# A change to a kernel

A Trainium2 kernel in raw Bass. Each change is traced through the code before it is run; then its result is given, and at the end why.

## The inputs

The reference program's inputs, by name, type and shape:

~~~text
L0_attn_x: float32 [16, 512, 128]
L0_attn_Wq: float32 [128, 128]
L0_attn_bq: float32 [128]
L0_attn_Wk: float32 [128, 128]
L0_attn_bk: float32 [128]
L0_attn_Wv: float32 [128, 128]
L0_attn_bv: float32 [128]
L0_attn_Wo: float32 [128, 128]
L0_attn_bo: float32 [128]
L0_attn_orf: float32 [32, 8]
L0_ffn_gate_W: float32 [128, 8]
L0_ffn_gate_b: float32 [8]
L0_ffn_W1: float32 [8, 128, 512]
L0_ffn_b1: float32 [8, 512]
L0_ffn_W2: float32 [8, 512, 128]
L0_ffn_b2: float32 [8, 128]
L0_c: float32 [16, 128]
L0_wmod: float32 [128, 768]
~~~

## The kernel

This version passes the check below. Parts that the changes do not touch are left out, as marked.

~~~python
from contextlib import ExitStack
import numpy as np
import concourse.bass as bass
from concourse import mybir
F32 = mybir.dt.float32
BF16 = mybir.dt.bfloat16
I32 = mybir.dt.int32
ACT = mybir.ActivationFunctionType
ALU = mybir.AluOpType
AX = mybir.AxisListType
B, L, D = 16, 512, 128
NH, DH, M = 16, 8, 32
E, DFF = 8, 512
P = 128
LT = L // P
NT = B * LT
NC = NH * M // P
CW = D // NC
FC = DFF // P
NBLK = NT + E
U = 8
R4 = 4
PITCH = NT * P + P
PADROW = E * PITCH
H2, X2, GT, ID, PW = 0, D, 2 * D, 3 * D, 3 * D + 8
NOROW = 1 << 20
FEPS = 1e-6
LNEPS = 1e-5
GMIN = 0.25
WB2, WB1 = DFF, DFF + D
WB = WB1 + FC
KP = P + 2
ROWS = 4
GA, SB, CB, GB = range(ROWS)
W_KA, W_KB, W_QA, W_QB, W_V, W_O = (i * P for i in range(6))
W_ORF = 6 * P
W_GATE = W_ORF + 2 * P
W_BIAS = W_GATE + CW
W_CT = W_BIAS + 4
W_END = W_CT + B
C_ID, C_MASK, C_TRI, C_NORM = 0, P, 2 * P, 3 * P
C_PREF = C_NORM + 2 * P
C_LIST = C_PREF + E
C_BLK = C_LIST + E
C_NUM = C_BLK + NBLK
C_PAD = C_NUM + LT
C_END = C_PAD + 1
R_BV, R_BO, R_GB = 0, D, 2 * D
R_END = R_GB + E
class Batch:
    def __init__(self, i, r):
        self.i, self.r = i, r
        self.v, self.half, self.par = 2 * i + r, i + r // 2, r % 2
    def __add__(self, n):
        return Batch(self.i, self.r + n)
def over_batches(eng, batch):
    batch(Batch(0, 0), first=True)
    batch(Batch(0, 1), second=True)
    batch(Batch(0, 2))
    with eng.Fori(1, B // 2 - 2) as i:
        batch(Batch(i, 1))
        batch(Batch(i, 2))
    batch(Batch(B // 2 - 2, 1))
    batch(Batch(B // 2 - 2, 2), ahead=False)
    batch(Batch(B // 2 - 1, 1), ahead=False, last=True)
class Steps:
    def __init__(self, eng, sem, base):
        self.eng, self.sem, self.base, self.n = eng, sem, base, 0
    def mark(self, instruction):
        instruction.then_inc(self.sem, 1)
        self.n += 1
    def wait(self):
        self.eng.wait_ge(self.sem, self.base + self.n)
def build(nc, x, weights, consts, rows, wmod, firsts, w2, out):
    lists = nc.dram_tensor("experts_lists", [PADROW + P, PW], F32).ap()
    mods = nc.dram_tensor("modulation_rows", [B, ROWS * D], F32).ap()
    with ExitStack() as ctx:
        def sb(name, shape, dt=F32):
            return ctx.enter_context(nc.sbuf_tensor(name, shape, dt))
        def pb(name):
            return ctx.enter_context(nc.psum_tensor(name, [P, 512], F32))
        def sem(name):
            return ctx.enter_context(nc.semaphore(name))
# ... lines 84 to 86 left out
        csb = sb("csb", [P, C_END])
# ... lines 88 to 91 left out
        ones32 = sb("ones32", [P, CW])
# ... lines 93 to 121 left out
        oT = sb("oT", [P, L])
        wo = sb("wo", [P, D])
        bog = sb("bog", [P, D])
        pay = [sb(f"pay{n}", [P, LT, PW]) for n in range(2)]
# ... lines 126 to 128 left out
        ones_bf = sb("ones_bf", [P, P], BF16)
# ... lines 130 to 133 left out
        seen = sb("seen", [P, E], BF16)
# ... lines 135 to 139 left out
        cnt_i = sb("cnt_i", [P, E], I32)
        cnt_b = sb("cnt_b", [P, E], I32)
        nblk = sb("nblk", [P, E])
        endblk = sb("endblk", [P, E])
        blk_ge = sb("blk_ge", [P, NBLK, E])
        blk_f = sb("blk_f", [P, NBLK])
        blk_r = sb("blk_r", [P, NBLK])
        blk_e = sb("blk_e", [P, NBLK], I32)
        blk_row = sb("blk_row", [P, NBLK], I32)
        xin = [sb(f"xin{u}", [P, PW]) for u in range(U)]
        xT = [sb(f"xT{u}", [P, P]) for u in range(2)]
        firsts_c = [sb(f"firsts_c{u}", [P, WB]) for u in range(R4)]
        g = [qf[:, u, :] for u in range(R4)]
        yb = [sb(f"yb{u}", [P, D]) for u in range(R4)]
        ids = [sb(f"ids{u}", [P, 1], I32) for u in range(R4)]
        F = [pb("ps_feat0"), pb("ps_feat1")]
        KV, G = pb("ps_kv"), pb("ps_den")
        H, I = pb("ps_out"), pb("ps_gate")
        PJ = [pb("ps_proj0"), pb("ps_proj1")]
        HID = [F[0], F[1], KV, G]
        XT = [H, I]
        Y = PJ
        ident = csb[:, C_ID:C_ID + P]
        mask = csb[:, C_MASK:C_MASK + P]
# ... lines 164 to 208 left out
        s_oT = sem("oT_ready")
# ... lines 210 to 220 left out
        s_lgT = sem("gateT_ready")
        s_lgt = sem("gate_transposed")
        s_rt = sem("routing_step")
        s_oh = sem("onehot_ready")
        s_rank = sem("rank_products")
        s_seen = sem("seen_updated")
        s_slot = sem("slots_ready")
        s_scat = [sem("rows_scattered_even"), sem("rows_scattered_odd")]
        s_end = sem("table_step")
        s_cnt = sem("count_product")
        s_cnti = sem("counts_ready")
        s_blk = sem("block_table_ready")
        s_xin = [sem(f"block_in{u}") for u in range(U)]
        s_bt = sem("block_transposed")
        s_bT = sem("block_T_ready")
# ... lines 236 to 238 left out
        s_y = sem("result_product")
        s_yb = sem("result_ready")
        s_yst = sem("result_step")
        s_yout = [sem(f"result_out{u}") for u in range(R4)]
        block = ctx.enter_context(nc.Block())
        def apart(eng):
            eng.wait_ge(s_w, 16)
        def snapped(eng, value):
            return value if isinstance(value, int) else eng.snap(value)
        @block.sync
        def _(sp):
# ... lines 250 to 265 left out
            with sp.Fori(1, B // 2) as i:
                for parity in range(2):
                    sp.wait_ge(s_x[parity], 16 * i)
                    load_x(2 * i + parity, parity)
            sp.dma_start(firsts_sb[:], firsts).then_inc(s_w1, 16)
            sp.dma_start(w2sb[:, :].rearrange("p (e c d) -> p e c d", e=E, c=FC),
                         w2.rearrange("e (c p) d -> p e c d", p=P)).then_inc(s_w2, 16)
            sp.wait_ge(s_pset, 5)
            sp.dma_start(lists[PADROW:PADROW + P, :], padding[:]).then_inc(s_pad, 16)
            sp.wait_ge(s_cnti, 1)
            for e in range(E):
                count = sp.value_load(cnt_i[0:1, e:e + 1], min_val=0, max_val=NT * P)
                sp.dma_start(lists[bass.ds(count + e * PITCH, P), :], padding[:]).then_inc(s_pad, 16)
            def load_block(k, u):
                row = sp.value_load(blk_row[0:1, bass.ds(k, 1)], min_val=0, max_val=PADROW)
                sp.dma_start(xin[u][:], lists[bass.ds(row, P), :]).then_inc(s_xin[u], 16)
            for n in range(2):
                sp.wait_ge(s_scat[n], 16 * LT * B // 2)
            sp.wait_ge(s_pad, 16 * (E + 1))
            sp.wait_ge(s_blk, 1)
            for u in range(U):
                load_block(u, u)
            with sp.Fori(0, NBLK // U - 1) as i:
                for u in range(U):
                    sp.wait_ge(s_yb, i * U + (u + 1))
                    load_block(i * U + (U + u), u)
        @block.gpsimd
        def _(pool):
            g_ = nc.gpsimd
            g_.memset(mhalf[:], -0.5).then_inc(s_pset, 1)
            g_.memset(padding[:], 0.0).then_inc(s_pset, 1)
            for n in range(2):
                g_.memset(pay[n][:, :, ID:PW], 0.0).then_inc(s_pset, 1)
            def rstd(b, which):
                ve, out_, ready, done = ((ve1, rstd1, s_var1, s_rstd1), (ve2, rstd2, s_var2, s_rstd2))[which]
                pool.wait_ge(ready, b.v + 1)
                g_.tensor_tensor(out_[:], ve[:], mhalf[:], ALU.pow).then_inc(done, 1)
# ... lines 303 to 318 left out
            def experts_input(b):
                h2 = pay[b.par][:, :, H2:H2 + D]
                apart(pool)
                pool.wait_ge(s_xn2, b.v + 1)
                g_.tensor_tensor(h2, xn2[:], modb[:, bass.ds(b.v, 1), CB, :].to_broadcast([P, LT, D]), ALU.mult)\
                    .then_inc(s_h2m, 1)
                apart(pool)
                pool.wait_ge(s_h2m, b.v + 1)
                g_.tensor_tensor(h2, h2, modb[:, bass.ds(b.v, 1), SB, :].to_broadcast([P, LT, D]), ALU.add)\
                    .then_inc(s_h2, 1)
            def scatter(b):
                value = snapped(pool, b.v + 1)
                apart(pool)
                pool.wait_ge(s_slot, value)
                pool.wait_ge(s_gb, value)
                for t in range(LT):
                    g_.indirect_dma_start(out=lists, in_=pay[b.par][:, t, :], in_offset=None,
                                          out_offset=bass.IndirectOffsetOnAxis(ap=slot[b.par][:, t:t + 1], axis=0))\
                        .then_inc(s_scat[b.par], 16)
            def batch(b, first=False, second=False, last=False, ahead=True):
                if first:
                    pool.wait_ge(s_r, 16)
                    pool.wait_ge(s_mb, 16)
                gated(b, first)
                if not first:
                    rstd(b + -1, 1)
                    experts_input(b + -1)
                if not first and not second:
                    scatter(b + -2)
                if ahead:
                    rstd(b + 2, 0)
            rstd(Batch(0, 0), 0)
            rstd(Batch(0, 1), 0)
            over_batches(pool, batch)
            end = Batch(0, B)
            rstd(end + -1, 1)
            experts_input(end + -1)
            scatter(end + -2)
            scatter(end + -1)
            rows_out = out.rearrange("b l d -> (b l) d")
            last_row = pool.to_reg(B * L - 1)
            def store(k, u):
                value = pool.to_reg(2 * k + 2)
                apart(pool)
                pool.wait_ge(s_yst, value)
                y = yb[u % R4]
                g_.tensor_tensor(y[:], y[:], xin[u][:, X2:X2 + D], ALU.add).then_inc(s_yb, 1)
                value = pool.to_reg(k + 1)
                apart(pool)
                pool.wait_ge(s_yb, value)
                g_.indirect_dma_start(out=rows_out, in_=yb[u % R4][:], in_offset=None,
                                      out_offset=bass.IndirectOffsetOnAxis(ap=ids[u % R4][:, 0:1], axis=0),
                                      bounds_check=last_row, oob_is_err=False).then_inc(s_yout[u % R4], 16)
            with pool.Fori(0, NBLK // U) as i:
                for u in range(U):
                    store(i * U + u, u)
            for u in range(R4):
                pool.wait_ge(s_yout[u], 16 * NBLK // R4)
        @block.scalar
        def _(act):
            a = nc.scalar
            act.wait_ge(s_w, 16)
            a.activation(silu[:, 0, :], wsb[:, W_CT:W_CT + B], ACT.Exp, scale=-1.0).then_inc(s_silue, 1)
            def squares(b, i):
# ... lines 383 to 385 left out
            def values(b, i):
                a.activation(stack[i][0:64, :], PJ[i % 2][0:64, :], ACT.Identity,
                             bias=wsb[0:64, W_BIAS + i:W_BIAS + i + 1]).then_inc(s_qv, 1)
            def feature(b, j):
                act.wait_ge(s_feat, 2 * NC * b.v + j + 1)
                src = F[j % 2][:, :]
                if j < LT:
                    dst, src = kf[:, j, :, 0:P], src.rearrange("p (c m) -> p c m", c=NC)
                else:
                    dst = qf[:, j - LT, :]
                a.activation(dst, src, ACT.Exp).then_inc(s_exp, 1)
            def h2T_copy(b):
                act.wait_ge(s_h2t, b.v + 1)
                a.activation(h2T[:], I[:], ACT.Copy).then_inc(s_h2T, 1)
            def gate_rows(b):
                if not (isinstance(b.half, int) and b.half == 0):
                    value = snapped(act, 16 * LT * b.half)
                    apart(act)
                    act.wait_ge(s_scat[b.par], value)
                a.activation(pay[b.par][:, :, GT:GT + D],
                             modb[:, bass.ds(b.v, 1), GB, :].to_broadcast([P, LT, D]), ACT.Copy).then_inc(s_gb, 1)
# ... lines 407 to 431 left out
                    values(Batch(0, 0), n)
            over_batches(act, batch)
            end = Batch(0, B)
            h2T_copy(end + -1)
            gate_rows(end + -1)
            def copy_xT(k, u):
                act.wait_ge(s_bt, k + 1)
                a.activation(xT[u % 2][:], XT[u % 2][:, 0:P], ACT.Copy).then_inc(s_bT, 1)
            def turn(i, last=False):
                for u in range(U):
                    if not (last and u == U - 1):
                        copy_xT(i * U + (u + 1), u + 1)
                    act.wait_ge(s_hid, i * U + (u + 1))
                    for c in range(FC):
                        ins = a.activation(g[u % R4][:, c * P:(c + 1) * P], HID[u % R4][:, c * P:(c + 1) * P],
                                           ACT.Gelu, bias=firsts_c[u % R4][:, WB1 + c:WB1 + c + 1])
                    ins.then_inc(s_gelu, 1)
            act.wait_ge(s_blk, 1)
            copy_xT(0, 0)
            with act.Fori(0, NBLK // U - 1) as i:
                turn(i)
            turn(NBLK // U - 1, last=True)
        @block.vector
        def _(dve):
# ... lines 456 to 518 left out
            def normalise(b, which, first=False):
                mv, rstd, xn, rdy, done = ((mv1, rstd1, xn1, s_rstd1, s_xn1), (mv2, rstd2, xn2, s_rstd2, s_xn2))[which]
                dve.wait_ge(rdy, b.v + 1)
                if not first:
                    dve.wait_ge(s_h2m if which else s_t1, b.v)
                for t in range(LT):
                    ins = v.tensor_scalar(xn[:, t, :], ln_row(b, which, t), mv[:, t, 0:1], rstd[:, t:t + 1],
                                          ALU.subtract, ALU.mult)
                ins.then_inc(done, 1)
# ... lines 528 to 531 left out
            def values(b, i):
                dve.wait_ge(s_proj, 5 * b.v + i + 1)
                v.tensor_scalar(stack[i][0:64, :], PJ[i % 2][0:64, :], wsb[0:64, W_BIAS + i:W_BIAS + i + 1], None,
                                ALU.add).then_inc(s_kval, 1)
# ... lines 536 to 549 left out
            def attention(b):
# ... lines 551 to 553 left out
                dve.wait_ge(s_num, b.v + 1)
                v.scalar_tensor_tensor(out=oT[:], in0=KV[:], scalar=kveps[:, 0:1], in1=rden[:],
                                       op0=ALU.add, op1=ALU.mult).then_inc(s_oT, 1)
            def residual(b):
                dve.wait_ge(s_op, b.v + 1)
                dve.wait_ge(s_xb, b.v + 1)
                if not (isinstance(b.half, int) and b.half == 0):
                    dve.wait_ge(s_scat[b.par], 16 * LT * b.half)
                v.tensor_tensor(pay[b.par][:, :, X2:X2 + D], H[:, :].rearrange("p (t d) -> p t d", t=LT),
                                xall[:, bass.ds(b.v * LT, LT), :], ALU.add).then_inc(s_x2, 1)
            def second_stats(b):
                value = snapped(dve, b.v + 1)
                apart(dve)
                dve.wait_ge(s_x2, value)
                stats(b, 1)
            def gateT(b):
                dve.wait_ge(s_lg, b.v + 1)
                v.tensor_copy(lgT[:], I[:, 0:P]).then_inc(s_lgT, 1)
# ... lines 572 to 588 left out
            def slots(b):
# ... lines 590 to 597 left out
                s.mark(v.tensor_tensor(rk[:], rk[:], oh[:], ALU.mult))
                s.wait()
                v.tensor_scalar(num[:], num[:], float(L), None, ALU.add)
                s.mark(v.tensor_reduce(out=slot_f[:], in_=rk[:], op=ALU.add, axis=AX.X))
                s.wait()
                v.tensor_copy(slot[b.par][:], slot_f[:]).then_inc(s_slot, 1)
            def batch(b, first=False, second=False, last=False, ahead=True):
                v_values(b)
                if not last:
                    normalise(b + 1, 0)
                if not first and not second:
                    experts(b + -2)
                if not first:
                    residual(b + -1)
                if not first:
                    second_stats(b + -1)
                if not last:
                    modulate(b + 1)
                if not first:
                    normalise(b + -1, 1, first=second)
                kv_values(b, first)
                if not first and not second:
                    slots(b + -2)
                if not last:
                    values(b + 1, 0)
# ... lines 623 to 635 left out
            values(start, 1)
            dve.wait_ge(s_r, 16)
            over_batches(dve, batch)
            experts(end + -2)
            residual(end + -1)
            second_stats(end + -1)
            normalise(end + -1, 1)
            slots(end + -2)
            gateT(end + -1)
            experts(end + -1)
            slots(end + -1)
            s = Steps(dve, s_end, 0)
            dve.wait_ge(s_cnt, 1)
            v.tensor_copy(cnt_i[:], F[0][:, 0:E]).then_inc(s_cnti, 1)
            s.mark(v.tensor_scalar(nblk[:], F[0][:, 0:E], float(P - 1), None, ALU.add))
            s.wait()
            s.mark(v.tensor_copy(cnt_b[:], nblk[:]))
            s.wait()
            s.mark(v.tensor_scalar(cnt_b[:], cnt_b[:], P.bit_length() - 1, None, ALU.arith_shift_right))
            s.wait()
            s.mark(v.tensor_copy(nblk[:], cnt_b[:]))
            s.wait()
            s.mark(v.tensor_tensor_scan(out=endblk[:], data0=ones32[:, 0:E], data1=nblk[:], initial=0.0,
                                        op0=ALU.mult, op1=ALU.add))
            s.wait()
            numbers = csb[:, C_BLK:C_BLK + NBLK]
            s.mark(v.tensor_tensor(blk_ge[:], numbers.unsqueeze(2).to_broadcast([P, NBLK, E]),
                                   endblk[:, :].unsqueeze(1).to_broadcast([P, NBLK, E]), ALU.is_ge))
            s.wait()
            s.mark(v.tensor_reduce(out=blk_f[:], in_=blk_ge[:], op=ALU.add, axis=AX.X))
            s.wait()
            s.mark(v.tensor_tensor(blk_ge[:], blk_ge[:], nblk[:, :].unsqueeze(1).to_broadcast([P, NBLK, E]), ALU.mult))
            s.wait()
            s.mark(v.tensor_reduce(out=blk_r[:], in_=blk_ge[:], op=ALU.add, axis=AX.X))
            s.wait()
            s.mark(v.scalar_tensor_tensor(out=blk_r[:], in0=blk_r[:], scalar=-1.0, in1=numbers,
                                          op0=ALU.mult, op1=ALU.add))
            s.wait()
            s.mark(v.scalar_tensor_tensor(out=blk_r[:], in0=blk_f[:], scalar=float(PITCH // P), in1=blk_r[:],
                                          op0=ALU.mult, op1=ALU.add))
            s.wait()
            v.tensor_scalar(blk_f[:], blk_f[:], float(E - 1), None, ALU.min)
            s.mark(v.tensor_scalar(blk_r[:], blk_r[:], float(P), float(PADROW), ALU.mult, ALU.min))
            s.wait()
            v.tensor_copy(blk_e[:], blk_f[:])
            v.tensor_copy(blk_row[:], blk_r[:]).then_inc(s_blk, 1)
            dve.wait_ge(s_blk, 1)
            dve.wait_ge(s_w1, 16)
            def expert_of(k):
                return dve.value_load(blk_e[0:1, bass.ds(k, 1)], min_val=0, max_val=E - 1)
            def copy_firsts(i, u):
                k = i * U + u
                e = expert_of(k)
                if not (isinstance(k, int) and k < R4):
                    apart(dve)
                    dve.wait_ge(s_yst, 2 * k - (2 * R4 - 1))
                v.tensor_copy(firsts_c[u % R4][:], firsts_sb[:, bass.ds(e * WB, WB)]).then_inc(s_fc, 1)
            def gated_result(i, u):
                k = i * U + u
                y, ring = yb[u % R4], u % R4
                dve.wait_ge(s_y, k + 1)
                if not (isinstance(k, int) and k < R4):
                    dve.wait_ge(s_yout[ring], 16 * (i * (U // R4) + u // R4))
                v.tensor_tensor(y[:], Y[u % 2][:, 0:D], firsts_c[ring][:, WB2:WB2 + D], ALU.add).then_inc(s_yst, 1)
                v.tensor_copy(ids[ring][:], xin[u % U][:, ID:ID + 1].bitcast(I32))
                dve.wait_ge(s_yst, 2 * k + 1)
                v.tensor_tensor(y[:], y[:], xin[u % U][:, GT:GT + D], ALU.mult).then_inc(s_yst, 1)
            def turn(i, first=False, last=False):
                for u in range(U):
                    if not (first and u < 2):
                        gated_result(i, u - 2)
                    if not (last and u >= U - 2):
                        copy_firsts(i, u + 2)
            copy_firsts(0, 0)
            copy_firsts(0, 1)
            turn(0, first=True)
            with dve.Fori(1, NBLK // U - 1) as i:
                turn(i)
            turn(NBLK // U - 1, last=True)
            for u in range(2):
                gated_result(NBLK // U - 1, U - 2 + u)
        @block.tensor
        def _(pe):
            mm, tr = nc.tensor.matmul, nc.tensor.transpose
# ... lines 720 to 796 left out
                    ins = mm(KV[c * CW:(c + 1) * CW, :], kvm[:, c * CW:(c + 1) * CW], qf[:, c, :],
                             start=True, stop=True)
                ins.then_inc(s_num, 1)
            def out_project(b, last=False):
                pe.wait_ge(s_oT, b.v + 1)
                pe.wait_ge(s_wo, b.v + 1)
                if not last:
                    pe.wait_ge(s_hT, b.v + 2)
                for t in range(LT):
                    ins = mm(H[:, t * P:(t + 1) * P], oT[:, t * P:(t + 1) * P], wo[:], start=True, stop=True)
                ins.then_inc(s_op, 1)
            def transpose_h2(b, first=False):
                pe.wait_ge(s_h2, b.v + 1)
                if not first:
                    pe.wait_ge(s_slot, b.v)
                for t in range(LT):
                    ins = tr(I[:, t * P:(t + 1) * P], pay[b.par][:, t, H2:H2 + D], ident)
                ins.then_inc(s_h2t, 1)
            def gate(b):
                pe.wait_ge(s_h2T, b.v + 1)
                for t in range(LT):
                    ins = mm(I[t * CW:(t + 1) * CW, 0:P], wsb[:, W_GATE:W_GATE + CW], h2T[:, t * P:(t + 1) * P],
                             start=True, stop=True)
                ins.then_inc(s_lg, 1)
            def gate_transpose(b):
                pe.wait_ge(s_lgT, b.v + 1)
                tr(I[:, P:2 * P], lgT[:], ident).then_inc(s_lgt, 1)
            def rank(b, first=False):
                pe.wait_ge(s_oh, b.v + 1)
                if not first:
                    pe.wait_ge(s_seen, b.v)
                out_ = I[:, 2 * P:2 * P + LT * E].rearrange("p (t e) -> p t e", t=LT)
                mm(out_, tri[:], oh[:], start=True, stop=False)
                for t in range(1, LT):
                    mm(out_[:, t:LT, :], ones_bf[:], oh[:, 0:LT - t, :], start=False, stop=False)
                mm(out_, ones_bf[:], seen[:, :].unsqueeze(1).to_broadcast([P, LT, E]), start=False, stop=True)\
                    .then_inc(s_rank, 1)
            def batch(b, first=False, second=False, last=False, ahead=True):
                feature(b, 0, first)
                feature(b, 1, first)
                project(b, 4)
                if not first and not second:
                    gate_transpose(b + -2)
                if not first:
                    out_project(b + -1)
                for j in range(2, LT + 2):
                    feature(b, j)
                if not last:
                    transpose_xn(b + 1, first)
                kv_product(b, first)
                if not first and not second:
                    rank(b + -2, first=isinstance(b.v, int) and b.v == 2)
                feature(b, LT + 2)
                feature(b, LT + 3)
                if not last:
                    project(b + 1, 0)
# ... lines 853 to 868 left out
            for i in range(4):
                project(start, i, first=True)
            over_batches(pe, batch)
            gate_transpose(end + -2)
            out_project(end + -1, last=True)
            rank(end + -2)
            transpose_h2(end + -1)
            gate(end + -1)
            gate_transpose(end + -1)
            rank(end + -1)
            pe.wait_ge(s_seen, B)
            mm(F[0][:, 0:E], ones_bf[:], seen[:], start=True, stop=True).then_inc(s_cnt, 1)
            pe.wait_ge(s_blk, 1)
            pe.wait_ge(s_w2, 16)
            def transpose_block(k, u, loads):
                pe.wait_ge(s_xin[u % U], 16 * loads)
                tr(XT[u % 2][:, 0:P], xin[u % U][:, H2:H2 + D], ident).then_inc(s_bt, 1)
            def hidden(k, u):
                pe.wait_ge(s_fc, k + 1)
                pe.wait_ge(s_bT, k + 1)
                for c in range(FC):
                    ins = mm(HID[u % R4][:, c * P:(c + 1) * P], firsts_c[u % R4][:, c * P:(c + 1) * P], xT[u % 2][:],
                             start=True, stop=True)
                ins.then_inc(s_hid, 1)
# ... lines 893 to 898 left out
                    ins = mm(Y[u % 2][:, 0:D], g[u % R4][:, c * P:(c + 1) * P], w2sb[:, bass.ds(e * DFF + c * D, D)],
                             start=(c == 0), stop=(c == FC - 1))
                ins.then_inc(s_y, 1)
            def turn(i, first=False, last=False):
                for u in range(U):
                    k = i * U + u
                    if not (last and u == U - 1):
                        transpose_block(k + 1, u + 1, i + 1 + (u + 1) // U)
                    hidden(k, u)
                    if not (first and u < 2):
                        second(k - 2, (u - 2) % U, early=first and u < 4)
            transpose_block(0, 0, 1)
            turn(0, first=True)
            with pe.Fori(1, NBLK // U - 1) as i:
                turn(i)
            turn(NBLK // U - 1, last=True)
            for u in range(2):
                second(NBLK - 2 + u, U - 2 + u)
def program(nc, ins, outs):
    build(nc, *ins, *outs)
_OUT = (B, L, D)
def _constants():
# ... lines 921 to 927 left out
        c[64 + r, C_NORM + head * M:C_NORM + (head + 1) * M] = -1.0 / (2.0 * DH ** 0.5)
    c[:, C_PREF:C_PREF + E] = np.arange(E, 0, -1)
    c[:, C_LIST:C_LIST + E] = np.arange(E) * PITCH
    c[:, C_BLK:C_BLK + NBLK] = np.arange(NBLK)
    c[:, C_NUM:C_NUM + LT] = p[:, None] * LT + np.arange(LT)
    c[:, C_PAD] = NOROW + p
    return c
def kernel(L0_attn_x, L0_attn_Wq, L0_attn_bq, L0_attn_Wk, L0_attn_bk, L0_attn_Wv, L0_attn_bv, L0_attn_Wo,
           L0_attn_bo, L0_attn_orf, L0_ffn_gate_W, L0_ffn_gate_b, L0_ffn_W1, L0_ffn_b1, L0_ffn_W2, L0_ffn_b2,
           L0_c, L0_wmod):
# ... lines 938 to 962 left out
    ins = {"x": a(L0_attn_x), "weights": w, "consts": _constants(), "rows": rows, "wmod": a(L0_wmod),
           "firsts": firsts.reshape(P, E * WB),
           "w2": a(L0_ffn_W2)}
    nc = bacc.Bacc("TRN2", target_bir_lowering=False, num_devices=1)
    arrays = {f"in_{n}": np.ascontiguousarray(v) for n, v in ins.items()}
    aps = [nc.dram_tensor(n, v.shape, mybir.dt.from_np(v.dtype), kind="ExternalInput").ap()
           for n, v in arrays.items()]
    out = nc.dram_tensor("out", _OUT, F32, kind="ExternalOutput").ap()
# ... lines 971 to 974 left out
~~~

## The check

Each version is built for the chip and then run in the instruction-level simulator with its race detector on. The run must end, and the outputs must be finite and agree with the reference within bounds. A version can fail by a data race, a semaphore race, a deadlock, NaN or inf, wrong values, a read of memory that it has not written, or a refusal by the build. The simulator fills memory that was never written with NaN and refuses most reads of bytes that still belong to an earlier tile. The race detector takes semaphore waits and drains, with what follows from them, as order. Queue order serves between TensorE's matmuls and transposes, except in the row-tile case below; on another engine it does not order a compute instruction's write after an earlier compute instruction's read, whatever the distance. It also counts as data races, when nothing orders them, two engines on one PSUM bank and 32-partition quadrant, reads included; two matmuls from different row tiles of one tiling mode into one bank and quadrant; and two Pool instructions in which different Q7 cores both read or both write the same 16 partitions, the cores being counted from each operand's start partition. A wait on an engine's compute instruction covers its earlier compute instructions. Most reads of SBUF or PSUM bytes last written under another tensor's name are refused, padding included.

## Change 1, to the kernel above

~~~diff
--- before.py
+++ after.py
@@ -20,6 +20,8 @@
 NBLK = NT + E
 U = 8
 R4 = 4
+KNOWN = B - 3
+EARLY = (KNOWN * L - E * (P - 1) + P - 1) // P // U * U
 PITCH = NT * P + P
 PADROW = E * PITCH
 H2, X2, GT, ID, PW = 0, D, 2 * D, 3 * D, 3 * D + 8
@@ -41,10 +43,10 @@
 C_ID, C_MASK, C_TRI, C_NORM = 0, P, 2 * P, 3 * P
 C_PREF = C_NORM + 2 * P
 C_LIST = C_PREF + E
-C_BLK = C_LIST + E
-C_NUM = C_BLK + NBLK
+C_NUM = C_LIST + E
 C_PAD = C_NUM + LT
-C_END = C_PAD + 1
+C_P = C_PAD + 1
+C_END = C_P + 1
 R_BV, R_BO, R_GB = 0, D, 2 * D
 R_END = R_GB + E
 class Batch:
@@ -141,23 +143,24 @@
         cnt_b = sb("cnt_b", [P, E], I32)
         nblk = sb("nblk", [P, E])
         endblk = sb("endblk", [P, E])
-        blk_ge = sb("blk_ge", [P, NBLK, E])
-        blk_f = sb("blk_f", [P, NBLK])
-        blk_r = sb("blk_r", [P, NBLK])
+        done = sb("done", [P, E + 1])
+        jump = sb("jump", [P, E])
+        tab = sb("tab", [P, 2])
+        tmp = sb("tmp", [P, 2, E])
         blk_e = sb("blk_e", [P, NBLK], I32)
         blk_row = sb("blk_row", [P, NBLK], I32)
         xin = [sb(f"xin{u}", [P, PW]) for u in range(U)]
         xT = [sb(f"xT{u}", [P, P]) for u in range(2)]
         firsts_c = [sb(f"firsts_c{u}", [P, WB]) for u in range(R4)]
         g = [qf[:, u, :] for u in range(R4)]
-        yb = [sb(f"yb{u}", [P, D]) for u in range(R4)]
-        ids = [sb(f"ids{u}", [P, 1], I32) for u in range(R4)]
+        yb = [sb(f"yb{u}", [P, D]) for u in range(U)]
+        ids = [sb(f"ids{u}", [P, 1], I32) for u in range(U)]
         F = [pb("ps_feat0"), pb("ps_feat1")]
         KV, G = pb("ps_kv"), pb("ps_den")
         H, I = pb("ps_out"), pb("ps_gate")
         PJ = [pb("ps_proj0"), pb("ps_proj1")]
         HID = [F[0], F[1], KV, G]
-        XT = [H, I]
+        XT = H
         Y = PJ
         ident = csb[:, C_ID:C_ID + P]
         mask = csb[:, C_MASK:C_MASK + P]
@@ -228,6 +231,8 @@
         s_scat = [sem("rows_scattered_even"), sem("rows_scattered_odd")]
         s_end = sem("table_step")
         s_cnt = sem("count_product")
+        s_tab = sem("table_columns")
+        s_tabT = sem("table_transposed")
         s_cnti = sem("counts_ready")
         s_blk = sem("block_table_ready")
         s_xin = [sem(f"block_in{u}") for u in range(U)]
@@ -239,7 +244,7 @@
         s_y = sem("result_product")
         s_yb = sem("result_ready")
         s_yst = sem("result_step")
-        s_yout = [sem(f"result_out{u}") for u in range(R4)]
+        s_yout = [sem(f"result_out{u}") for u in range(U)]
         block = ctx.enter_context(nc.Block())
         def apart(eng):
             eng.wait_ge(s_w, 16)
@@ -272,23 +277,29 @@
                          w2.rearrange("e (c p) d -> p e c d", p=P)).then_inc(s_w2, 16)
             sp.wait_ge(s_pset, 5)
             sp.dma_start(lists[PADROW:PADROW + P, :], padding[:]).then_inc(s_pad, 16)
+            def load_block(k, u):
+                row = sp.value_load(blk_row[0:1, bass.ds(k, 1)], min_val=0, max_val=PADROW)
+                sp.dma_start(xin[u][:], lists[bass.ds(row, P), :]).then_inc(s_xin[u], 16)
+            def load_turns(start, stop):
+                with sp.Fori(start, stop) as i:
+                    for u in range(U):
+                        sp.wait_ge(s_yb, i * U + (u + 1))
+                        load_block(i * U + (U + u), u)
+            for n in range(2):
+                sp.wait_ge(s_scat[n], 16 * LT * ((KNOWN + 1 - n) // 2))
+            sp.wait_ge(s_blk, 1)
+            for u in range(U):
+                load_block(u, u)
+            load_turns(0, EARLY // U - 1)
             sp.wait_ge(s_cnti, 1)
             for e in range(E):
                 count = sp.value_load(cnt_i[0:1, e:e + 1], min_val=0, max_val=NT * P)
                 sp.dma_start(lists[bass.ds(count + e * PITCH, P), :], padding[:]).then_inc(s_pad, 16)
-            def load_block(k, u):
-                row = sp.value_load(blk_row[0:1, bass.ds(k, 1)], min_val=0, max_val=PADROW)
-                sp.dma_start(xin[u][:], lists[bass.ds(row, P), :]).then_inc(s_xin[u], 16)
             for n in range(2):
                 sp.wait_ge(s_scat[n], 16 * LT * B // 2)
             sp.wait_ge(s_pad, 16 * (E + 1))
-            sp.wait_ge(s_blk, 1)
-            for u in range(U):
-                load_block(u, u)
-            with sp.Fori(0, NBLK // U - 1) as i:
-                for u in range(U):
-                    sp.wait_ge(s_yb, i * U + (u + 1))
-                    load_block(i * U + (U + u), u)
+            sp.wait_ge(s_blk, 2)
+            load_turns(EARLY // U - 1, NBLK // U - 1)
         @block.gpsimd
         def _(pool):
             g_ = nc.gpsimd
@@ -326,12 +337,12 @@
                 pool.wait_ge(s_h2m, b.v + 1)
                 g_.tensor_tensor(h2, h2, modb[:, bass.ds(b.v, 1), SB, :].to_broadcast([P, LT, D]), ALU.add)\
                     .then_inc(s_h2, 1)
-            def scatter(b):
+            def scatter(b, tiles=range(LT)):
                 value = snapped(pool, b.v + 1)
                 apart(pool)
                 pool.wait_ge(s_slot, value)
                 pool.wait_ge(s_gb, value)
-                for t in range(LT):
+                for t in tiles:
                     g_.indirect_dma_start(out=lists, in_=pay[b.par][:, t, :], in_offset=None,
                                           out_offset=bass.IndirectOffsetOnAxis(ap=slot[b.par][:, t:t + 1], axis=0))\
                         .then_inc(s_scat[b.par], 16)
@@ -351,29 +362,28 @@
             rstd(Batch(0, 1), 0)
             over_batches(pool, batch)
             end = Batch(0, B)
-            rstd(end + -1, 1)
-            experts_input(end + -1)
             scatter(end + -2)
-            scatter(end + -1)
             rows_out = out.rearrange("b l d -> (b l) d")
             last_row = pool.to_reg(B * L - 1)
             def store(k, u):
-                value = pool.to_reg(2 * k + 2)
-                apart(pool)
-                pool.wait_ge(s_yst, value)
-                y = yb[u % R4]
-                g_.tensor_tensor(y[:], y[:], xin[u][:, X2:X2 + D], ALU.add).then_inc(s_yb, 1)
                 value = pool.to_reg(k + 1)
                 apart(pool)
                 pool.wait_ge(s_yb, value)
-                g_.indirect_dma_start(out=rows_out, in_=yb[u % R4][:], in_offset=None,
-                                      out_offset=bass.IndirectOffsetOnAxis(ap=ids[u % R4][:, 0:1], axis=0),
-                                      bounds_check=last_row, oob_is_err=False).then_inc(s_yout[u % R4], 16)
-            with pool.Fori(0, NBLK // U) as i:
+                g_.indirect_dma_start(out=rows_out, in_=yb[u][:], in_offset=None,
+                                      out_offset=bass.IndirectOffsetOnAxis(ap=ids[u][:, 0:1], axis=0),
+                                      bounds_check=last_row, oob_is_err=False).then_inc(s_yout[u], 16)
+            between = {1: lambda: rstd(end + -1, 1), 3: lambda: experts_input(end + -1)}
+            for t in range(LT):
+                between[U - 1 + t] = lambda t=t: scatter(end + -1, [t])
+            for k in range(2 * U):
+                store(k, k % U)
+                if k in between:
+                    between[k]()
+            with pool.Fori(2, NBLK // U) as i:
                 for u in range(U):
                     store(i * U + u, u)
-            for u in range(R4):
-                pool.wait_ge(s_yout[u], 16 * NBLK // R4)
+            for u in range(U):
+                pool.wait_ge(s_yout[u], 16 * NBLK // U)
         @block.scalar
         def _(act):
             a = nc.scalar
@@ -432,12 +442,10 @@
                     values(Batch(0, 0), n)
             over_batches(act, batch)
             end = Batch(0, B)
-            h2T_copy(end + -1)
-            gate_rows(end + -1)
             def copy_xT(k, u):
                 act.wait_ge(s_bt, k + 1)
-                a.activation(xT[u % 2][:], XT[u % 2][:, 0:P], ACT.Copy).then_inc(s_bT, 1)
-            def turn(i, last=False):
+                a.activation(xT[u % 2][:], XT[:, 0:P], ACT.Copy).then_inc(s_bT, 1)
+            def turn(i, last=False, between={}):
                 for u in range(U):
                     if not (last and u == U - 1):
                         copy_xT(i * U + (u + 1), u + 1)
@@ -446,9 +454,11 @@
                         ins = a.activation(g[u % R4][:, c * P:(c + 1) * P], HID[u % R4][:, c * P:(c + 1) * P],
                                            ACT.Gelu, bias=firsts_c[u % R4][:, WB1 + c:WB1 + c + 1])
                     ins.then_inc(s_gelu, 1)
-            act.wait_ge(s_blk, 1)
+                    for step in between.get(u, []):
+                        step()
             copy_xT(0, 0)
-            with act.Fori(0, NBLK // U - 1) as i:
+            turn(0, between={6: [lambda: h2T_copy(end + -1), lambda: gate_rows(end + -1)]})
+            with act.Fori(1, NBLK // U - 1) as i:
                 turn(i)
             turn(NBLK // U - 1, last=True)
         @block.vector
@@ -554,12 +564,12 @@
                 dve.wait_ge(s_num, b.v + 1)
                 v.scalar_tensor_tensor(out=oT[:], in0=KV[:], scalar=kveps[:, 0:1], in1=rden[:],
                                        op0=ALU.add, op1=ALU.mult).then_inc(s_oT, 1)
-            def residual(b):
+            def residual(b, bank=H):
                 dve.wait_ge(s_op, b.v + 1)
                 dve.wait_ge(s_xb, b.v + 1)
                 if not (isinstance(b.half, int) and b.half == 0):
                     dve.wait_ge(s_scat[b.par], 16 * LT * b.half)
-                v.tensor_tensor(pay[b.par][:, :, X2:X2 + D], H[:, :].rearrange("p (t d) -> p t d", t=LT),
+                v.tensor_tensor(pay[b.par][:, :, X2:X2 + D], bank[:, :].rearrange("p (t d) -> p t d", t=LT),
                                 xall[:, bass.ds(b.v * LT, LT), :], ALU.add).then_inc(s_x2, 1)
             def second_stats(b):
                 value = snapped(dve, b.v + 1)
@@ -601,12 +611,70 @@
                 s.mark(v.tensor_reduce(out=slot_f[:], in_=rk[:], op=ALU.add, axis=AX.X))
                 s.wait()
                 v.tensor_copy(slot[b.par][:], slot_f[:]).then_inc(s_slot, 1)
+            def table(part):
+                s = Steps(dve, s_end, steps[0])
+                counts = I[:, 2 * P + LT * E:2 * P + LT * E + E]
+                dve.wait_ge(s_cnt, part + 1)
+                if part == 0:
+                    s.mark(v.tensor_copy(cnt_b[:], counts))
+                else:
+                    v.tensor_copy(cnt_i[:], counts).then_inc(s_cnti, 1)
+                    s.mark(v.tensor_scalar(nblk[:], counts, float(P - 1), None, ALU.add))
+                    s.wait()
+                    s.mark(v.tensor_copy(cnt_b[:], nblk[:]))
+                s.wait()
+                s.mark(v.tensor_scalar(cnt_b[:], cnt_b[:], P.bit_length() - 1, None, ALU.arith_shift_right))
+                s.wait()
+                s.mark(v.tensor_copy(nblk[:], cnt_b[:]))
+                s.wait()
+                if part == 0:
+                    s.mark(v.memset(done[:], 0.0))
+                    s.wait()
+                s.mark(v.tensor_tensor(nblk[:], nblk[:], done[:, 0:E], ALU.subtract))
+                s.wait()
+                v.scalar_tensor_tensor(out=jump[:], in0=nblk[:], scalar=-1.0, in1=done[:, 1:E + 1],
+                                       op0=ALU.mult, op1=ALU.add)
+                s.mark(v.tensor_tensor_scan(out=endblk[:], data0=ones32[:, 0:E], data1=nblk[:], initial=0.0,
+                                            op0=ALU.mult, op1=ALU.add))
+                s.wait()
+                s.mark(v.tensor_tensor(jump[:], jump[:], done[:, 0:E], ALU.subtract))
+                s.wait()
+                s.mark(v.tensor_scalar(jump[:], jump[:], float(PITCH // P), None, ALU.add))
+                s.wait()
+                number = csb[:, C_P:C_P + 1]
+                v.scalar_tensor_tensor(out=tmp[:, 0, :], in0=endblk[:], scalar=number, in1=ones32[:, 0:E],
+                                       op0=ALU.is_le, op1=ALU.mult, accum_out=tab[:, 0:1])
+                s.mark(v.scalar_tensor_tensor(out=tmp[:, 1, :], in0=endblk[:], scalar=number, in1=jump[:],
+                                              op0=ALU.is_le, op1=ALU.mult, accum_out=tab[:, 1:2]))
+                s.wait()
+                v.tensor_scalar(tab[:, 0:1], tab[:, 0:1], float(E - 1), None, ALU.min)
+                s.mark(v.tensor_scalar(tab[:, 1:2], tab[:, 1:2], number, done[:, 0:1], ALU.add, ALU.add))
+                s.wait()
+                v.tensor_scalar(tab[:, 1:2], tab[:, 1:2], float(P), float(PADROW), ALU.mult, ALU.min)\
+                    .then_inc(s_tab, 1)
+                if part == 0:
+                    s.mark(v.tensor_scalar(endblk[:], endblk[:], float(EARLY), None, ALU.min))
+                    dve.wait_ge(s_tab, 1)
+                    s.wait()
+                    v.tensor_copy(done[:, 0:1], endblk[:, 0:1])
+                    s.mark(v.tensor_tensor(done[:, 1:E], endblk[:, 1:E], endblk[:, 0:E - 1], ALU.subtract))
+                    s.wait()
+                steps[0] += s.n
+            def table_rows(part):
+                at, n = (0, EARLY) if part == 0 else (EARLY, NBLK - EARLY)
+                dve.wait_ge(s_tabT, part + 1)
+                v.tensor_copy(blk_e[0:1, at:at + n], I[0:1, 0:n])
+                v.tensor_copy(blk_row[0:1, at:at + n], I[0:1, P:P + n]).then_inc(s_blk, 1)
+                dve.wait_ge(s_blk, part + 1)
+            steps = [0]
             def batch(b, first=False, second=False, last=False, ahead=True):
                 v_values(b)
                 if not last:
                     normalise(b + 1, 0)
                 if not first and not second:
                     experts(b + -2)
+                if last:
+                    table(0)
                 if not first:
                     residual(b + -1)
                 if not first:
@@ -616,6 +684,8 @@
                 if not first:
                     normalise(b + -1, 1, first=second)
                 kv_values(b, first)
+                if last:
+                    table_rows(0)
                 if not first and not second:
                     slots(b + -2)
                 if not last:
@@ -636,50 +706,6 @@
             values(start, 1)
             dve.wait_ge(s_r, 16)
             over_batches(dve, batch)
-            experts(end + -2)
-            residual(end + -1)
-            second_stats(end + -1)
-            normalise(end + -1, 1)
-            slots(end + -2)
-            gateT(end + -1)
-            experts(end + -1)
-            slots(end + -1)
-            s = Steps(dve, s_end, 0)
-            dve.wait_ge(s_cnt, 1)
-            v.tensor_copy(cnt_i[:], F[0][:, 0:E]).then_inc(s_cnti, 1)
-            s.mark(v.tensor_scalar(nblk[:], F[0][:, 0:E], float(P - 1), None, ALU.add))
-            s.wait()
-            s.mark(v.tensor_copy(cnt_b[:], nblk[:]))
-            s.wait()
-            s.mark(v.tensor_scalar(cnt_b[:], cnt_b[:], P.bit_length() - 1, None, ALU.arith_shift_right))
-            s.wait()
-            s.mark(v.tensor_copy(nblk[:], cnt_b[:]))
-            s.wait()
-            s.mark(v.tensor_tensor_scan(out=endblk[:], data0=ones32[:, 0:E], data1=nblk[:], initial=0.0,
-                                        op0=ALU.mult, op1=ALU.add))
-            s.wait()
-            numbers = csb[:, C_BLK:C_BLK + NBLK]
-            s.mark(v.tensor_tensor(blk_ge[:], numbers.unsqueeze(2).to_broadcast([P, NBLK, E]),
-                                   endblk[:, :].unsqueeze(1).to_broadcast([P, NBLK, E]), ALU.is_ge))
-            s.wait()
-            s.mark(v.tensor_reduce(out=blk_f[:], in_=blk_ge[:], op=ALU.add, axis=AX.X))
-            s.wait()
-            s.mark(v.tensor_tensor(blk_ge[:], blk_ge[:], nblk[:, :].unsqueeze(1).to_broadcast([P, NBLK, E]), ALU.mult))
-            s.wait()
-            s.mark(v.tensor_reduce(out=blk_r[:], in_=blk_ge[:], op=ALU.add, axis=AX.X))
-            s.wait()
-            s.mark(v.scalar_tensor_tensor(out=blk_r[:], in0=blk_r[:], scalar=-1.0, in1=numbers,
-                                          op0=ALU.mult, op1=ALU.add))
-            s.wait()
-            s.mark(v.scalar_tensor_tensor(out=blk_r[:], in0=blk_f[:], scalar=float(PITCH // P), in1=blk_r[:],
-                                          op0=ALU.mult, op1=ALU.add))
-            s.wait()
-            v.tensor_scalar(blk_f[:], blk_f[:], float(E - 1), None, ALU.min)
-            s.mark(v.tensor_scalar(blk_r[:], blk_r[:], float(P), float(PADROW), ALU.mult, ALU.min))
-            s.wait()
-            v.tensor_copy(blk_e[:], blk_f[:])
-            v.tensor_copy(blk_row[:], blk_r[:]).then_inc(s_blk, 1)
-            dve.wait_ge(s_blk, 1)
             dve.wait_ge(s_w1, 16)
             def expert_of(k):
                 return dve.value_load(blk_e[0:1, bass.ds(k, 1)], min_val=0, max_val=E - 1)
@@ -690,30 +716,45 @@
                     apart(dve)
                     dve.wait_ge(s_yst, 2 * k - (2 * R4 - 1))
                 v.tensor_copy(firsts_c[u % R4][:], firsts_sb[:, bass.ds(e * WB, WB)]).then_inc(s_fc, 1)
-            def gated_result(i, u):
+            def result(i, u):
                 k = i * U + u
-                y, ring = yb[u % R4], u % R4
+                y, token = yb[u % U], ids[u % U]
                 dve.wait_ge(s_y, k + 1)
-                if not (isinstance(k, int) and k < R4):
-                    dve.wait_ge(s_yout[ring], 16 * (i * (U // R4) + u // R4))
-                v.tensor_tensor(y[:], Y[u % 2][:, 0:D], firsts_c[ring][:, WB2:WB2 + D], ALU.add).then_inc(s_yst, 1)
-                v.tensor_copy(ids[ring][:], xin[u % U][:, ID:ID + 1].bitcast(I32))
+                if not (isinstance(k, int) and k < U):
+                    dve.wait_ge(s_yout[u % U], 16 * (i + u // U))
+                v.tensor_tensor(y[:], Y[u % 2][:, 0:D], firsts_c[u % R4][:, WB2:WB2 + D], ALU.add).then_inc(s_yst, 1)
+                v.tensor_copy(token[:], xin[u % U][:, ID:ID + 1].bitcast(I32))
                 dve.wait_ge(s_yst, 2 * k + 1)
                 v.tensor_tensor(y[:], y[:], xin[u % U][:, GT:GT + D], ALU.mult).then_inc(s_yst, 1)
-            def turn(i, first=False, last=False):
+                dve.wait_ge(s_yst, 2 * k + 2)
+                v.tensor_tensor(y[:], y[:], xin[u % U][:, X2:X2 + D], ALU.add).then_inc(s_yb, 1)
+            def turn(i, first=False, last=False, between={}):
                 for u in range(U):
                     if not (first and u < 2):
-                        gated_result(i, u - 2)
+                        result(i, u - 2)
                     if not (last and u >= U - 2):
                         copy_firsts(i, u + 2)
+                    for step in between.get(u, []):
+                        step()
             copy_firsts(0, 0)
             copy_firsts(0, 1)
-            turn(0, first=True)
-            with dve.Fori(1, NBLK // U - 1) as i:
+            turn(0, first=True, between={
+                0: [lambda: experts(end + -2)],
+                1: [lambda: slots(end + -2)],
+                2: [lambda: residual(end + -1, bank=I)],
+                3: [lambda: second_stats(end + -1)],
+                5: [lambda: normalise(end + -1, 1)],
+                7: [lambda: gateT(end + -1)]})
+            turn(1, between={
+                0: [lambda: experts(end + -1)],
+                1: [lambda: slots(end + -1)],
+                3: [lambda: table(1)],
+                5: [lambda: table_rows(1)]})
+            with dve.Fori(2, NBLK // U - 1) as i:
                 turn(i)
             turn(NBLK // U - 1, last=True)
             for u in range(2):
-                gated_result(NBLK // U - 1, U - 2 + u)
+                result(NBLK // U - 1, U - 2 + u)
         @block.tensor
         def _(pe):
             mm, tr = nc.tensor.matmul, nc.tensor.transpose
@@ -797,13 +838,15 @@
                     ins = mm(KV[c * CW:(c + 1) * CW, :], kvm[:, c * CW:(c + 1) * CW], qf[:, c, :],
                              start=True, stop=True)
                 ins.then_inc(s_num, 1)
-            def out_project(b, last=False):
+            def out_project(b, last=False, bank=H):
                 pe.wait_ge(s_oT, b.v + 1)
                 pe.wait_ge(s_wo, b.v + 1)
-                if not last:
+                if last:
+                    pe.wait_ge(s_slot, B - 1)
+                else:
                     pe.wait_ge(s_hT, b.v + 2)
                 for t in range(LT):
-                    ins = mm(H[:, t * P:(t + 1) * P], oT[:, t * P:(t + 1) * P], wo[:], start=True, stop=True)
+                    ins = mm(bank[:, t * P:(t + 1) * P], oT[:, t * P:(t + 1) * P], wo[:], start=True, stop=True)
                 ins.then_inc(s_op, 1)
             def transpose_h2(b, first=False):
                 pe.wait_ge(s_h2, b.v + 1)
@@ -831,12 +874,23 @@
                     mm(out_[:, t:LT, :], ones_bf[:], oh[:, 0:LT - t, :], start=False, stop=False)
                 mm(out_, ones_bf[:], seen[:, :].unsqueeze(1).to_broadcast([P, LT, E]), start=False, stop=True)\
                     .then_inc(s_rank, 1)
+            def count(part):
+                pe.wait_ge(s_seen, B if part else KNOWN)
+                mm(I[:, 2 * P + LT * E:2 * P + LT * E + E], ones_bf[:], seen[:], start=True, stop=True)\
+                    .then_inc(s_cnt, 1)
+            def table_transpose(part):
+                pe.wait_ge(s_tab, part + 1)
+                for n in range(2):
+                    ins = tr(I[0:1, n * P:(n + 1) * P], tab[:, n:n + 1], ident)
+                ins.then_inc(s_tabT, 1)
             def batch(b, first=False, second=False, last=False, ahead=True):
                 feature(b, 0, first)
                 feature(b, 1, first)
                 project(b, 4)
                 if not first and not second:
                     gate_transpose(b + -2)
+                if last:
+                    count(0)
                 if not first:
                     out_project(b + -1)
                 for j in range(2, LT + 2):
@@ -846,6 +900,8 @@
                 kv_product(b, first)
                 if not first and not second:
                     rank(b + -2, first=isinstance(b.v, int) and b.v == 2)
+                if last:
+                    table_transpose(0)
                 feature(b, LT + 2)
                 feature(b, LT + 3)
                 if not last:
@@ -869,20 +925,11 @@
             for i in range(4):
                 project(start, i, first=True)
             over_batches(pe, batch)
-            gate_transpose(end + -2)
-            out_project(end + -1, last=True)
-            rank(end + -2)
-            transpose_h2(end + -1)
-            gate(end + -1)
-            gate_transpose(end + -1)
-            rank(end + -1)
-            pe.wait_ge(s_seen, B)
-            mm(F[0][:, 0:E], ones_bf[:], seen[:], start=True, stop=True).then_inc(s_cnt, 1)
             pe.wait_ge(s_blk, 1)
             pe.wait_ge(s_w2, 16)
             def transpose_block(k, u, loads):
                 pe.wait_ge(s_xin[u % U], 16 * loads)
-                tr(XT[u % 2][:, 0:P], xin[u % U][:, H2:H2 + D], ident).then_inc(s_bt, 1)
+                tr(XT[:, 0:P], xin[u % U][:, H2:H2 + D], ident).then_inc(s_bt, 1)
             def hidden(k, u):
                 pe.wait_ge(s_fc, k + 1)
                 pe.wait_ge(s_bT, k + 1)
@@ -899,17 +946,32 @@
                     ins = mm(Y[u % 2][:, 0:D], g[u % R4][:, c * P:(c + 1) * P], w2sb[:, bass.ds(e * DFF + c * D, D)],
                              start=(c == 0), stop=(c == FC - 1))
                 ins.then_inc(s_y, 1)
-            def turn(i, first=False, last=False):
+            def turn(i, first=False, last=False, between={}):
                 for u in range(U):
                     k = i * U + u
+                    if first and u == 2:
+                        pe.wait_ge(s_oT, B)
+                    hidden(k, u)
                     if not (last and u == U - 1):
                         transpose_block(k + 1, u + 1, i + 1 + (u + 1) // U)
-                    hidden(k, u)
                     if not (first and u < 2):
                         second(k - 2, (u - 2) % U, early=first and u < 4)
+                    for step in between.get(u, []):
+                        step()
             transpose_block(0, 0, 1)
-            turn(0, first=True)
-            with pe.Fori(1, NBLK // U - 1) as i:
+            turn(0, first=True, between={
+                0: [lambda: gate_transpose(end + -2)],
+                1: [lambda: rank(end + -2)],
+                2: [lambda: out_project(end + -1, last=True, bank=I)],
+                6: [lambda: transpose_h2(end + -1)],
+                7: [lambda: gate(end + -1)]})
+            turn(1, between={
+                0: [lambda: gate_transpose(end + -1)],
+                1: [lambda: rank(end + -1)],
+                2: [lambda: count(1)],
+                4: [lambda: table_transpose(1)]})
+            pe.wait_ge(s_blk, 2)
+            with pe.Fori(2, NBLK // U - 1) as i:
                 turn(i)
             turn(NBLK // U - 1, last=True)
             for u in range(2):
@@ -928,9 +990,9 @@
         c[64 + r, C_NORM + head * M:C_NORM + (head + 1) * M] = -1.0 / (2.0 * DH ** 0.5)
     c[:, C_PREF:C_PREF + E] = np.arange(E, 0, -1)
     c[:, C_LIST:C_LIST + E] = np.arange(E) * PITCH
-    c[:, C_BLK:C_BLK + NBLK] = np.arange(NBLK)
     c[:, C_NUM:C_NUM + LT] = p[:, None] * LT + np.arange(LT)
     c[:, C_PAD] = NOROW + p
+    c[:, C_P] = p
     return c
 def kernel(L0_attn_x, L0_attn_Wq, L0_attn_bq, L0_attn_Wk, L0_attn_bk, L0_attn_Wv, L0_attn_bv, L0_attn_Wo,
            L0_attn_bo, L0_attn_orf, L0_ffn_gate_W, L0_ffn_gate_b, L0_ffn_W1, L0_ffn_b1, L0_ffn_W2, L0_ffn_b2,
~~~

### Trace

1. Hunks in order.
- Constants: `KNOWN` = 13, `EARLY` = (6656 − 1016 + 127)//128//8·8 = 45//8·8 = 40; `C_BLK` goes, `C_P` comes.
- Buffers: `done`, `jump`, `tab`, `tmp` replace `blk_ge/f/r`; `yb`, `ids` grow to 8; `XT` becomes bank `H` alone.
- Semaphores: `s_tab`, `s_tabT` are new; `s_yout` grows to 8.
- SP: 40 blocks load after `s_scat` 448/384 and `s_blk` 1; the rest load after padding and `s_blk` 2.
- Pool: `scatter` takes tiles; the `X2` add leaves `store`; batch 15's work moves between stores.
- ACT: `copy_xT` reads `H`; `h2T_copy(15)` and `gate_rows(15)` move into turn 0; the `s_blk` wait goes.
- DVE: `residual` takes a bank; `table` and `table_rows` read `I`; the old tail goes; `result` increments `s_yb`.
- PE: `out_project` takes a bank; `count` and `table_transpose` write `I`; `hidden` now precedes `transpose_block`; the tail moves into turns 0 and 1.
- `_constants`: column `C_P` = p.

2. Left out, among others: `experts`, the head of `slots`, `kv_product`, `feature`, `second`, and the ends of DVE's and PE's `batch`. Their roles are taken only as far as the printed semaphore counts force them.

3. New operands. `tr(I[0:1, n*P:(n+1)*P], tab[:, n:n+1], ident)` turns [128,1] into [1,128] in fp32. `count` writes columns 288 to 295 of `I`, inside the bank. The pointer scalars `number` and `done[:, 0:1]` are both fp32. Each new DVE instruction has at most one PSUM input. SBUF gains 4·512 B of `yb` and loses 2304 B of `blk_ge`. `done` is memset in part 0 and waited on before the subtract. `tab` is written through `accum_out` before it is read. The Trainium skill does not say whether the builder accepts `accum_out` on this form.

4. Where does `s_seen` reach 13? `rank(b)` waits `s_seen >= b.v` and reads `seen`, so the update for batch b follows `rank(b)`. The passing tail ends with `experts(15)`, `slots(15)` and waits `s_seen >= B`. Value 16 therefore follows `rank(15)`, and the only DVE step after it is `slots(15)`. So `slots(b)` brings `s_seen` to b+1, and 13 comes from `slots(12)`, run in DVE's `batch(14)`.

5. Is `count(0)` kept apart from the reader of the gate transpose? PE's order in batch 15 (`last=True`) is `project(15,4)`, `gate_transpose(13)`, `count(0)`, `out_project(14)`.
- `gate_transpose(13)`: `tr(I[:, P:2 * P], lgT[:], ident).then_inc(s_lgt, 1)` brings `s_lgt` to 14.
- `count(0)`: `pe.wait_ge(s_seen, KNOWN)`, then `mm(I[:, 288:296], ones_bf, seen)` over all 128 partitions.
- DVE in batch 15: `v_values(15)`, `experts(13)`, `table(0)`.

No printed function waits on `s_lgt`. The step that stands between `s_lgt` and the `s_oh` that `rank` needs is `experts`, so it is the consumer of `I[:, 128:256]`. The diff does not touch it.

Is the count ordered after that read? Its only wait is value 13, posted by `slots(12)` a batch earlier, which covers DVE only up to that point. Is it ordered before the read? That needs a DVE wait on `count(0)` or a later PE instruction ahead of `experts(13)`. `dve.wait_ge(s_cnt, 1)` sits in `table(0)`, after `experts`. In the passing code the next PE write to `I` after `gate_transpose` was `rank`, held by `pe.wait_ge(s_oh, b.v + 1)`; `count(0)` now comes in front of that wait.

The Trainium skill, "PSUM — Partial Sum Buffer", states that two engines on one bank and quadrant collide even at disjoint columns. Columns 288–295 against 128–255 therefore give no protection. A PE write and a DVE read of bank `I` are unordered on every schedule.

6. A second place in the same batch. `table(0)` reads the counts with `v.tensor_copy(cnt_b[:], counts)` after `experts(13)` has posted `s_oh` = 14. `rank(13)` writes `I[:, 256:288]` after waiting `s_oh` 14 and `s_seen` 13, and both are earlier than that copy. Only a wait inside `feature` or `kv_product` could order the two, and those lines are left out. This remains open.

7. `table_transpose(0)` waits `s_tab` 1, which covers the counts read. `table_rows(0)` waits `s_tabT` 1, which also covers `rank(13)`; `slots(13)` follows on DVE. The next writer, `transpose_h2(14)`, waits `s_slot >= 14`, posted after both. This chain is closed.

8. Table values, part 0. `nblk` = count>>7 gives full blocks only, and their sum is at least 45, so rows 0–39 lie in filled blocks. The row block is p + done₀ + Σ(65 − nblk_e + done_{e+1} − done_e) over finished experts, which equals e·65 + done_e + (p − start_e). In part 1 the remainder is at most 72 − 40 = 32 = `NBLK − EARLY`. `done[:, E]` stays 0, and surplus blocks clamp to `PADROW`. The write to `done` waits `s_tab` and `s.wait()`.

9. SP. 448 = 64·7 covers batches 0,2,…,12 and 384 = 64·6 covers batches 1,…,11. `scatter(13)` and `scatter(14)` follow `residual(13)` and `residual(14)`, which wait these same values, so later increments cannot fill the counts. `load_turns(0,4)` loads blocks 8–39 on `s_yb` 1–32; `load_turns(4,8)` loads 40–71 after `s_blk` 2. Later scatters land at ranks above the earlier counts, outside the early blocks.

10. `XT = H`. `transpose_block(k+1)` follows `hidden(k)`, which waits `s_bT >= k+1`, so the copy of block k is done. The first transpose follows `s_blk` 1, posted after `residual(14)` read `H`. `copy_xT(k+2)` overwrites `xT[k%2]` after `s_bt >= k+3`, whose transpose is later than `hidden(k)`. `hidden(2)` into `KV` waits `s_oT >= 16`.

11. `result` rings. At i=1, u=0 the call is `result(1,-2)`, k=6, below `U`, with no wait. At k=8 it waits `s_yout[0] >= 16`. In the loop at i=2, u=−2, k=14, it waits `s_yout[6] >= 16`, from store 6. The final wait is 16·72//8 = 144, nine stores per slot. `s_yb` now covers every `xin` read on DVE.

12. Tail progress. `out_project(15)` waits `s_slot` 15 from `slots(14)` (DVE turn 0, u=1), which needs `rank(14)` (PE u=1). `rstd(15,1)` sits after store 1; `result(1)` runs at DVE u=3, before `second_stats(15)`. `experts_input(15)` sits after store 3; `result(3)` and `normalise` run at u=5. `transpose_h2(15)` at PE u=6 then proceeds, and `gateT(15)` at DVE u=7 follows `result(5)`, whose `second(5)` precedes `gate(15)`. No cycle shows. In part 1, `count(1)` waits `s_seen` 16, which comes after `experts(15)`, so the fault of step 5 does not recur there.

13. Weighing. Step 5 is met first, in batch 15, and holds on every schedule; it rests on `experts` being the reader of `I[:, P:2P]`, which the `s_lgt` and `s_oh` chain points to. Step 6 is a possible second conflict on the same bank. A build refusal over `accum_out` is the smaller alternative. The forecast is a data race on PSUM bank `I` between `count(0)` and `experts(13)`.

Verdict before the run: it fails with a data race (chance of passing: 7 in 100).

### Result

The version failed with a data race.

~~~text
PsumBankConflict: PSUM bank conflict (core 0): DVE READ(ps_gate) and the earlier PE WRITE(ps_gate) both use PSUM bank 5, partitions 0-31, and nothing orders them: the earlier instruction is PE instruction #1258 and engine DVE is only synchronized with PE instructions through #1257.
Prior Instruction I-4755 :  PE Matmult wait:S[seen_updated]>=13 out=[dt.float32@ps_gate_set+288:[[512, 128], [1, 8]]] in=[dt.bfloat16@seen_set:[[8, 128], [1, 8]], dt.bfloat16@ones_bf_set:[[128, 128], [1, 128]]] start_tensor_calc=True stop_tensor_calc=True tile_size=(128, 128) tile_position=(0, 0)  update:S[count_product]++1
Current Instruction I-2670 : DVE TensorTensor wait:S[gate_transposed]>=14 out=[dt.float32@lg_set:[[32, 128], [1, 32]]] in=[dt.float32@ps_gate_set+128:[[512, 128], [32, 4], [1, 8]], dt.float32@rsb_set+256:[[264, 128], [0, 4], [1, 8]]] op=AluOpType.add  update:S[routing_step]++1
~~~

## Trying a fix

Step 5 found this: PE #1258 (I-4755, `ps_gate` column 288, `seen_updated` 13) is `count(0)`; DVE I-2670, synchronized through #1257, likely reads in `experts(13)`. `count(0)` needs `s_oh` 14. Step 6's copy must precede `rank(13)`, and `slots(15)` should finish before `count(1)` writes the same bank.

~~~diff
--- before.py
+++ after.py
@@ -877,4 +877,5 @@
             def count(part):
                 pe.wait_ge(s_seen, B if part else KNOWN)
+                pe.wait_ge(s_slot if part else s_oh, B if part else KNOWN + 1)
                 mm(I[:, 2 * P + LT * E:2 * P + LT * E + E], ones_bf[:], seen[:], start=True, stop=True)\
                     .then_inc(s_cnt, 1)
@@ -900,4 +901,6 @@
                 kv_product(b, first)
                 if not first and not second:
+                    if last:
+                        pe.wait_ge(s_tab, 1)
                     rank(b + -2, first=isinstance(b.v, int) and b.v == 2)
                 if last:
~~~

`s_oh` 14 follows the gate read, `s_tab` 1 follows the counts copy, and `s_slot` 16 follows every read in `slots(15)`. None of the three waits needs a later PE instruction: `experts(13)` needs only `gate_transpose(13)`, `table(0)` only `count(0)`, and `slots(15)` only `rank(15)`. The remaining risk is a second fault in the interleaved tail or in the left-out lines, since the run stopped in batch 15. That keeps the chance well below certainty. Chance of passing: 77 in 100.

The patched version passed the check.

The patched version passed, which confirms the three waits together; none was tested alone, and the version was not run on a chip. The patch cures the reported conflict. It also adds order: TensorE holds `out_project(14)` behind the post of `s_oh` 14, and `rank(13)` behind the post of `s_tab` 1 in `table(0)`. That `s_oh` 14 comes after the gate read rests on left-out lines; the pass bears it out.

The forecast's "`slots(15)` only `rank(15)`" leaves out one wait: `result(1, -1)`, ahead of `slots(15)`, waits `s_y` 8, which `second(7)` posts. As `second(7)` precedes `rank(15)` on TensorE, no later PE instruction is needed. That `slots(15)` has unfinished reads at `s_seen` 16 is a guess at left-out lines.

## Why change 1 failed

The deciding rule stands in the Trainium skill, "PSUM — Partial Sum Buffer": two engines on one bank and quadrant collide even at disjoint columns. By that page a chip that overlapped them would raise `PSUM_COLLISION` and could read wrong logits (not run).

In the passing kernel the next printed write to `I` after `gate_transpose` was `rank`, behind `s_oh`, and the count matmul went to `F[0]`.

The trace in hindsight. Step 5 decided it: same pair, waits 13 and 14, bank `I`.

Steps 4 and 5 inferred from semaphore counts that `slots(b)` posts `s_seen` and that `experts` reads `I[:, 128:256]`; both places are left out. The message confirms a DVE read at +128 behind `gate_transposed >= 14`; it does not show who posts `seen_updated`.

Step 6, the counts read against `rank(13)`, was never reported. In the patched version `pe.wait_ge(s_tab, 1)` in front of `rank(13)` orders that read first, so whether a left-out wait already did stays open.

Step 3's doubt is settled for the builder: `accum_out` was accepted, since the version built and ran.

To carry over. When a matmul is inserted into a PSUM bank and 32-partition quadrant that another engine reads or writes nearby, even at unused columns, find the wait that places it before or after each such access. A reader's wait on the preceding TensorE instruction does not cover the one issued next.
